# A change to a kernel

A Trainium2 kernel in Tile. Each change is traced through the code before it is run; then its result is given, and at the end why.

## The inputs

From the reference program:

~~~python
kernel_name = 'mk_conv_preact_d4_conv_nhwc128_a823c6'
~~~

The reference program's inputs, by name, type and shape:

~~~text
x: float32 [4, 56, 56, 128]
L0_conv_wq: float32 [128, 128]
L0_conv_bq: float32 [128]
L0_conv_wk: float32 [128, 128]
L0_conv_bk: float32 [128]
L0_conv_wv: float32 [128, 128]
L0_conv_bv: float32 [128]
L0_conv_wo: float32 [128, 128]
L0_conv_bo: float32 [128]
L0_conv_w1: float32 [128, 512]
L0_conv_b1: float32 [512]
L0_conv_w2: float32 [512, 128]
L0_conv_b2: float32 [128]
L0_conv_g1: float32 [128]
L0_conv_be1: float32 [128]
L0_conv_g2: float32 [128]
L0_conv_be2: float32 [128]
L1_conv_w_in: float32 [128, 512]
L1_conv_conv_w: float32 [3, 3, 1, 256]
L1_conv_conv_b: float32 [256]
L1_conv_w_xproj: float32 [256, 40]
L1_conv_w_dt: float32 [8, 256]
L1_conv_b_dt: float32 [256]
L1_conv_A_log: float32 [256, 16]
L1_conv_D_param: float32 [256]
L1_conv_ln_w: float32 [256]
L1_conv_ln_b: float32 [256]
L1_conv_w_out: float32 [256, 128]
L2_conv_kernel: float32 [3, 3, 128, 128]
L2_conv_bias: float32 [128]
L2_conv_offset_w: float32 [3, 3, 128, 18]
L2_conv_offset_b: float32 [18]
L3_conv_wq: float32 [128, 128]
L3_conv_bq: float32 [128]
L3_conv_wk: float32 [128, 128]
L3_conv_bk: float32 [128]
L3_conv_wv: float32 [128, 128]
L3_conv_bv: float32 [128]
L3_conv_wo: float32 [128, 128]
L3_conv_bo: float32 [128]
L3_conv_w1: float32 [128, 512]
L3_conv_b1: float32 [512]
L3_conv_w2: float32 [512, 128]
L3_conv_b2: float32 [128]
L3_conv_g1: float32 [128]
L3_conv_be1: float32 [128]
L3_conv_g2: float32 [128]
L3_conv_be2: float32 [128]
~~~

## The kernel

This version passes the check below. Parts that the changes do not touch are left out, as marked.

~~~python
import math
from contextlib import ExitStack
import numpy as np
import concourse.bass as bass
import concourse.tile as tile
from concourse import mybir
from concourse._compat import with_exitstack
F32 = mybir.dt.float32
F32R = mybir.dt.float32r
I32 = mybir.dt.int32
AF = mybir.ActivationFunctionType
ALU = mybir.AluOpType
AX = mybir.AxisListType
PSUM = bass.MemoryType.PSUM
DRAM = bass.MemoryType.DRAM
P = 128
HW = 56
# ... lines 18 to 21 left out
DK = P // NH
SCALE = 1.0 / math.sqrt(DK)
WS = 7
# ... lines 25 to 60 left out
    at, n = {}, 0
    for name, w in cols:
        at[name] = (n, w)
        n += w
    return at, n
class _Net:
# ... lines 67 to 93 left out
        self.xs = [wp.tile([P, L], F32, tag=f"x{i}", name=f"x{i}") for i in range(2)]
# ... lines 95 to 97 left out
        at, n = _offsets(COLS[layer])
# ... lines 99 to 156 left out
    def swin_prepare(self, layer):
        nc, w = self.nc, self.w[layer]
        boe = self.keep.tile([P, 1], F32, tag=f"boe_{layer}", name=f"boe_{layer}")
        with self.tc.tile_pool(name=f"prep_{layer}", bufs=1, space=PSUM) as ps:
            p = ps.tile([P, 512], F32, tag="mm", name="prep")
# ... lines 162 to 164 left out
    def window_pieces(self, wi):
        r0 = wi * WS + SHIFT
        cut = min(WS, HW - r0)
        rows = [(0, cut, r0)] + ([(cut, WS, 0)] if cut < WS else [])
        cc = HW - ((NWIN - 1) * WS + SHIFT)
        cols = [(0, NWIN - 1, 0, WS, SHIFT), (NWIN - 1, NWIN, 0, cc, HW - cc), (NWIN - 1, NWIN, cc, WS, 0)]
        for ra, rb, y in rows:
# ... lines 172 to 176 left out
    def windows(self, layer, x, x1, gn, sb, bank):
# ... lines 178 to 205 left out
        def keys(t):
            pk = later.pop(("k", t))[:, :BAND].rearrange("p (w k) -> p w k", k=n1)
            for h in range(NH):
                rows = slice(h * DK, (h + 1) * DK)
                nc.scalar.activation(kb[t % 2][rows, :, h, :], pk[rows], AF.Identity, bias=w["bk"][rows])
# ... lines 211 to 232 left out
        def normalize(t):
# ... lines 234 to 236 left out
            for j in range(2):
                rows = slice(64 * j, 64 * j + 64)
                nc.gpsimd.tensor_tensor(pz[t % 2][rows, :, j, :n1], s[rows], d[rows, :, None].to_broadcast([64, ng, n1]), ALU.mult)
# ... lines 240 to 248 left out
        def weigh(t):
            at, v = later.pop(("at", t)), later.pop(("v", t))
            po = bank("pwo")
            for r in range(NPR):
                for h in range(NH):
                    rows = slice(h * DK, (h + 1) * DK)
                    nc.tensor.matmul(po[rows, r * P : (r + 1) * P], lhsT=v[:, r * P + h * DK : r * P + (h + 1) * DK], rhs=at[:, r, h * P : (h + 1) * P], start=True, stop=True)
# ... lines 256 to 264 left out
    def attention(self, layer, b, x1, oT, sb):
# ... lines 266 to 284 left out
        with tc.manual_schedule():
# ... lines 286 to 297 left out
            def maxima_out(i, bank, tb):
# ... lines 299 to 301 left out
                ng = tb.tile([P, 2, NH], F32, tag="ng", name="ng")
                nc.vector.tensor_reduce(ng[:, :nb], mx[:, i : i + nb], AX.X, ALU.max, negate=True)
                yield
                n4 = tb.tile([P, 2, P], F32, tag="n4", name="n4")
# ... lines 306 to 313 left out
                hi = tb.tile([P, 2 * P], F32R, tag="hi", name="hi")
# ... lines 315 to 317 left out
            with tc.tile_pool(name="ap_sb", bufs=2) as tb, tc.tile_pool(name="ap_ps", bufs=8, space=PSUM) as ps:
                bank = lambda name: ps.tile([P, 512], F32, tag="mm", name=name)
                of_windows = self.windows(layer, x, x1, self.group_norm(b, tb, bank), tb, bank)
                self.table_of_both()
                ln = {}
                def center(c):
                    (pc,) = self.ln_center([x1[:, part((c + 3) % NCK)]], bank)
                    sq = tb.tile([P, 2, CH], F32, tag="ln_sq", name="ln_sq")
# ... lines 326 to 398 left out
                rows = [maxima_out(i, bank, tb) for i in (0, 2)]
                for _ in range(3):
                    for r in rows:
                        next(r)
            with tc.tile_pool(name="at_sb", bufs=2) as tb, tc.tile_pool(name="at_ps", bufs=2, space=PSUM) as ps:
                bank = lambda name: ps.tile([P, 512], F32, tag="mm", name=name, bufs=7)
# ... lines 405 to 407 left out
                def maxima(h, short):
# ... lines 409 to 421 left out
                    while undone and all(not t or t[0][0] >= undone[0] + size[undone[0]] for t in todo):
                        outs.append(maxima_out(undone.pop(0), bank, tb))
# ... lines 424 to 440 left out
                def score(g, h):
# ... lines 442 to 445 left out
                    if (g, p) not in es:
                        es[g, p] = tb.tile([P, 2, CH], F32, tag="e", name="e", bufs=12)
                    nc.tensor.matmul(t[:, :CH], lhsT=ks[head(h), k * KB : (k + 1) * KB], rhs=qs[head(h), part(qc)], start=False, stop=True)
                    nc.scalar.activation(es[g, p][:nk, j, :], t[:nk, :CH], AF.Exp, scale=SCALE)
                def summed(g, p):
                    qc, k = divmod(g, NKB)
                    nk = min(KB, L - k * KB)
                    if k == 0:
                        if qc not in sums:
                            sums[qc] = tb.tile([P, NH, CH], F32, tag="es", name="es")
# ... lines 456 to 461 left out
                def values(g):
# ... lines 463 to 470 left out
                    if k in by_ones(qc):
                        pd = bank("pd")
                        ones(nk, src, pd)
                        if k == by_ones(qc)[0]:
                            m["rest"] = tb.tile([P, CH], F32, tag="rest", name="rest")
# ... lines 476 to 480 left out
                    if k == NKB - 1:
                        m["ou"] = tb.tile([P, CH], F32, tag="ou", name="ou", bufs=1)
# ... lines 483 to 497 left out
                for g in range(ng + 8):
# ... lines 499 to 504 left out
                    first = (2 * p, 2 * p + 1)
# ... lines 506 to 508 left out
                    if g < ng:
                        maxima(early_max, True)
                        maxima(late_max, False)
                        for h in first:
                            shifted(g, h)
                        for h in first:
                            score(g, h)
                        summed(g, p)
                    if g < ng:
# ... lines 518 to 520 left out
                        maxima(first[0], False)
                        score(g, late_max)
                        maxima(first[1], False)
# ... lines 524 to 532 left out
    def swin_attention(self, layer, b, s1):
# ... lines 534 to 536 left out
        with self.tc.tile_pool(name="sw2", bufs=1) as s2:
# ... lines 538 to 549 left out
    def mlp(self, layer, b, x1, oT, last, alone):
        nc, tc, w, x = self.nc, self.tc, self.w[layer], self.x_of(b)
        with tc.tile_pool(name="mlp", bufs=2) as sb, tc.tile_pool(name="mlp_ps", bufs=1, space=PSUM) as ps:
            bank = lambda name, tag="mm": ps.tile([P, 512], F32, tag=tag, name=name, bufs={"mm": 6 if alone else 2, "pc": 2 if alone else 1}[tag])
# ... lines 554 to 587 left out
                    nc.tensor.matmul(m["py", n][:, :CH], lhsT=w["w2"][:, f * P : (f + 1) * P], rhs=h[:, f, :], start=(f == 0), stop=(f == 3))
            def store(n):
                del m["h", n]
                nc.vector.scalar_tensor_tensor(x[:, cols(n)], m.pop(("py", n))[:, :CH], w["b2"], x2[:, cols(n)], ALU.add, ALU.add)
# ... lines 592 to 641 left out
    def mamba_conv(self, b, s1, made, alone):
# ... lines 643 to 645 left out
        with tc.tile_pool(name="mc", bufs=2, reuse_waits="tile") as sb, tc.tile_pool(name="mc_ps", bufs=1, space=PSUM) as ps:
            bank = lambda name, tag="mm": ps.tile([P, 512], F32, tag=tag, name=name, bufs={"mm": 6 if alone else 2, "pc": 2 if alone else 1}[tag])
# ... lines 648 to 654 left out
            def diagonals():
                for i in range(KK):
                    nc.vector.tensor_scalar_mul(dg[:, i, :], self.ident, w["conv_w"][:, i : i + 1])
# ... lines 658 to 688 left out
            def rows(c):
                m["px", c] = bank("px")
                for j in range(2):
                    nc.tensor.matmul(m["px", c][:NX, :CH], lhsT=w["w_xproj"][:, j * NX : (j + 1) * NX], rhs=xa[:, j, part(c)], start=(j == 0), stop=(j == 1))
            def rows_out(c):
                m["xd", c] = sb.tile([NX, CH], F32, tag="xd", name="xd", bufs=3)
# ... lines 695 to 726 left out
                    f(c, *args)
                    return True
            def both(c, ks):
                taps(c, ks)
                conv(c, ks)
            normed(0)
            normed(1)
            for c in range(2):
                inputs(c)
                inputs_out(c)
                yield 1.8
            diagonals()
            normed(2)
            for c in range(NCK + 3):
                if do(delta, c - 2):
                    yield 1.7
                do(silu, c - 1)
                do(delta_out, c - 2)
                do(normed, c + 3)
                do(one_more, c - 3)
                if do(inputs, c + 2):
                    yield 1.8
                do(inputs_out, c + 2)
                if do(both, c, range(0, 3)):
                    yield 2.6
                if do(rows, c - 1):
                    yield 1.7
                do(rows_out, c - 1)
                if do(both, c, range(3, 6)):
                    yield 2.6
                do(logarithm, c - 3)
                do(exponential, c - 2)
                if do(both, c, range(6, KK)):
                    yield 2.6
                do(step_sizes, c - 3)
    def direction(self, t, d, r, n):
        a = t.rearrange("p j (h w) -> p j h w", w=HW)
        if d % 2 == 1:
            a = a.rearrange("p j h w -> p j w h")
        if d < 2:
            return a[:, :, r : r + n, :]
        return a[:, :, HW - r - n : HW - r, :][:, :, ::-1, ::-1]
    def mamba_scan(self, b, xa, ya, s1):
        nc, tc, w = self.nc, self.tc, self.w["L1"]
        A = self.A.rearrange("p (j n) -> p j n", n=NST)
        dmask, halves = self.w["C"]["dmask"][:TK, :], self.w["C"]["halves"][:YR, :]
        with tc.tile_pool(name="ms", bufs=2, reuse_waits="tile") as sb, tc.tile_pool(name="ms_ps", bufs=2, space=PSUM, reuse_waits="tile") as ps, tc.manual_schedule():
            carry = sb.tile([P, 2, 4, NST, 2], F32, tag="carry", name="carry", bufs=1)
            nc.vector.memset(carry, 0.0)
            das = [sb.tile([P, 2, NST, RW], F32, tag=f"da{i}", name=f"da{i}", bufs=1) for i in range(3)]
            for da in das:
                nc.gpsimd.memset(da[:, :, :, 0:2], 0.0)
            x2 = sb.tile([64 + NX, SC], F32R, tag="x2", name="x2", bufs=1)
            nc.gpsimd.memset(x2.bitcast(F32), 0.0)
            made, plan, soon = {}, {}, {}
            def at(t, f, plan=plan):
                plan.setdefault(t, []).append(f)
            def bank(name):
                return ps.tile([P, 512], F32, tag="mm", name=name)
            def chunk(c):
                m = made["c", c] = {}
                first = 32 * c
                def load():
                    m["xd"] = sb.tile([NX, SC], F32, tag="xd", name="xd", bufs=1)
                    nc.sync.dma_start(m["xd"], self.xd_d[b][:, c * SC : (c + 1) * SC])
                    m["dl"] = sb.tile([P, 2, SC], F32, tag="dl", name="dl")
                    nc.sync.dma_start(m["dl"], self.dl_d[b][:, :, c * SC : (c + 1) * SC])
                def split(k):
                    return k.rearrange("k (s t) -> k s t", t=TB)
                def high():
                    m["xs"] = sb.tile([NX, SC // TB, 4, TB], F32, tag="xs", name="xs", bufs=1)
                    m["xh"] = sb.tile([NX, SC], F32R, tag="xh", name="xh", bufs=1)
                    nc.scalar.copy(m["xh"], m["xd"])
                    for g in (0, 2):
                        nc.scalar.copy(m["xs"][:, :, g, :], split(m["xh"].bitcast(F32)))
                def low():
                    nc.gpsimd.tensor_tensor(m["xs"][:, :, 1, :], split(m["xd"]), split(m["xh"].bitcast(F32)), ALU.subtract)
                def low2():
                    nc.scalar.copy(m["xs"][:, :, 3, :], m["xs"][:, :, 1, :])
                def both():
# ... lines 807 to 816 stand in the diff
                src = made["c", s // 2]
                where = (s % 2) * 2 * HW
                def b_rows(r):
                    m["pb"] = bank("pbt")
                    for tb in range(2):
                        nc.tensor.transpose(
                            m["pb"][:TK, tb * NX : (tb + 1) * NX], src["xs"][:, (s % 2) * 4 + 2 * r + tb].rearrange("k g t -> k (g t)"), self.ident[:NX, :NX]
                        )
                def b_diag(r, tb):
                    t = m[r, tb] = sb.tile([TK, NST, TB], F32R, tag="dgb", name="dgb", bufs=6)
                    nc.vector.tensor_tensor(
                        t,
                        m["pb"][:TK, tb * NX + DTR : tb * NX + DTR + NST][:, :, None].to_broadcast([TK, NST, TB]),
                        dmask[:, None, :].to_broadcast([TK, NST, TB]),
                        ALU.mult,
                    )
                def c_spread(k):
                    if k == 0:
                        m["cb"] = sb.tile([P, NST, 2 * HW], F32, tag="cb", name="cb")
                    m["pc", k] = bank("pcb")
                    for i in range(4):
                        r = DTR + NST + 4 * k + i
                        nc.tensor.matmul(
                            m["pc", k][:, i * 2 * HW : (i + 1) * 2 * HW], lhsT=self.ident2[:, r : r + 1].to_broadcast([64 + NX, P]), rhs=x2[:, where : where + 2 * HW],
                            start=True, stop=True,
# ... lines 842 to 855 stand in the diff
                first = 8 * g - 15
                src = made["c", s // 2]
                dl = lambda: src["dl"][:, j, (s % 2) * 2 * HW : (s % 2 + 1) * 2 * HW].rearrange("p (r t) -> p r t", t=HW)
                flat = lambda t: t.rearrange("p d s g t -> p (d s) g t")
                def mult(d):
                    if d == 0:
                        made["du", s] = sb.tile([P, 2, 4, 2 * HW], F32, tag="du", name="du", bufs=1)
                    rows = src["dl"][:, :, (s % 2) * 2 * HW : (s % 2 + 1) * 2 * HW].rearrange("p j (r t) -> p j r t", t=HW)
                    nc.gpsimd.tensor_tensor(made["du", s][:, :, d, :].rearrange("p j (r t) -> p j r t", t=HW), rows, self.direction(xa, d, 2 * s, 2), ALU.mult)
                def decays(n):
                    m["da"] = das[g % 3]
                    for n in (n, n + 1):
                        nc.scalar.activation(m["da"][:, :, n, 2:], dl(), AF.Exp, scale=A[:, j, n : n + 1])
                def high():
                    m["dh"] = sb.tile([P, 4, 4, 4, TB], F32R, tag="dh", name="dh", bufs=1)
                    du = made["du", s][:, j].rearrange("p d (s t) -> p (d s) t", t=TB)
                    nc.scalar.copy(flat(m["dh"])[:, :, 0:2, :], du[:, :, None, :].to_broadcast([P, 16, 2, TB]))
                def low():
                    du = made["du", s][:, j].rearrange("p d (s t) -> p (d s) t", t=TB)
                    nc.gpsimd.tensor_tensor(flat(m["dh"])[:, :, 2, :], du, flat(m["dh"])[:, :, 0, :].bitcast(F32), ALU.subtract)
                def low2():
                    nc.scalar.copy(flat(m["dh"])[:, :, 3, :], flat(m["dh"])[:, :, 2, :].bitcast(F32))
                def turn(i):
                    m["pt", i] = bank("pt")
                    for d in range(4):
                        nc.tensor.transpose(m["pt", i][:TK, d * P : (d + 1) * P], m["dh"][:, d, i].bitcast(F32).rearrange("p g t -> p (g t)"), self.ident)
                def keep(i):
                    m["ut", i] = sb.tile([TK, 4, P], F32R, tag="ut", name="ut", bufs=6)
                    nc.scalar.copy(m["ut", i].rearrange("k d c -> k (d c)"), m.pop(("pt", i))[:TK, :])
                for d in range(4 * (1 - j)):
                    at(first - 2 + 2 * d, lambda d=d: mult(d))
                for i in range(8):
                    at(first + 5 + i, lambda i=i: decays(2 * i), soon)
                at(first + 5, high)
                at(first + 6, low)
                at(first + 8, low2)
                for i in range(4):
                    at(first + 10 + i, lambda i=i: keep(i))
                    at(first + 9 + i, lambda i=i: turn(i))
            units = [(g, r, d) for g in range(HW) for r in range(2) for d in range(4)]
            nu = len(units)
            banks, pairs, sums, backs = {}, {}, {}, {}
            def inputs(u):
                g, r, d = units[u]
                pu = ps.tile([P, 1024], F32, tag="dbu", name="dbu")
                pu = pu[:, 512 - UW // 2 : 512 + UW // 2].rearrange("p (n t) -> p n t", n=NST)
                for tb in range(2):
                    for h in range(2):
                        nc.tensor.matmul(
                            pu[:, 8 * h : 8 * h + 8, 2 + tb * TB : 2 + (tb + 1) * TB],
                            lhsT=made[g]["ut", 2 * r + tb][:, d, :],
                            rhs=made["r", g // 2][r, tb][:, 8 * h : 8 * h + 8, :].rearrange("k n t -> k (n t)"),
                            start=True,
                            stop=True,
                        )
                banks[u] = pu
            def inject(u):
                g, r, d = units[u]
                nc.scalar.copy(banks[u][:, :, 0:2], carry[:, g % 2, d])
            def scan(u):
                g, r, d = units[u]
                if d % 2 == 0:
                    pairs[u // 2] = sb.tile([P, 2, NST, RW], F32, tag="hs", name="hs", bufs=3)
                flat = lambda t: t.rearrange("p n t -> p (n t)")
                nc.vector.tensor_tensor_scan(flat(pairs[u // 2][:, d % 2]), flat(made[g]["da"][:, r]), flat(banks.pop(u)), 0.0, ALU.mult, ALU.add)
            def save(u):
                g, r, d = units[u]
                nc.scalar.copy(carry[:, g % 2, d], pairs[u // 2][:, d % 2, :, HW:])
            def weigh(u):
                g, r, d = units[u]
                hs = pairs[u // 2][:, d % 2, :, 2:]
                nc.gpsimd.tensor_tensor(hs, hs, made["r", g // 2]["cb"][:, :, r * HW : (r + 1) * HW], ALU.mult)
            def add_up(u):
                q, e = divmod(u, 2)
                if e == 0:
                    sums[q] = ps.tile([P, 512], F32, tag="yt", name="yt")
                hs = pairs[q][:, e].rearrange("p (n m) t -> p n (m t)", m=2)
                for n in range(NST // 2):
                    nc.tensor.matmul(
                        sums[q][:YR, e * P : (e + 1) * P], lhsT=hs[:, n, :], rhs=self.ident,
                        start=(n == 0), stop=(n == NST // 2 - 1), is_transpose=True,
                    )
                if e == 1:
                    pairs.pop(q)
            def sum_out(q):
                backs[q] = sb.tile([YR, 2, P], F32, tag="ys", name="ys", bufs=9)
                nc.scalar.copy(backs[q].rearrange("r e c -> r (e c)"), sums.pop(q)[:YR, : 2 * P])
            def back(s, e):
                pb = made["pb", s, e] = bank("pyb")
                for d in range(2):
                    for j in range(2):
                        for r in range(2):
                            t, n = backs[4 * (2 * s + j) + 2 * r + e], (2 * d + j) * 2 + r
                            nc.tensor.matmul(pb[:, n * HW : (n + 1) * HW], lhsT=t[:, d, :], rhs=halves, start=True, stop=True)
            def back_add(s, d):
                pb = made["pb", s, d // 2][:, 4 * HW * (d % 2) : 4 * HW * (d % 2 + 1)].rearrange("p (j r t) -> p j r t", j=2, t=HW)
                yv = self.direction(ya, d, 2 * s, 2)
                nc.vector.tensor_tensor(yv, yv, pb, ALU.add)
# ... lines 954 to 962 stand in the diff
                        at(t, lambda s=s, d=d: back(s, d // 2))
                    at(t + 1 + d % 2, lambda s=s, d=d: back_add(s, d))
            for u in range(-32, nu + 9):
                if 0 <= u - 1 < nu:
                    save(u - 1)
                if 0 <= u + 1 < nu:
                    inputs(u + 1)
                for f in soon.pop(u, ()):
                    f()
                if 0 <= u - 1 < nu:
                    weigh(u - 1)
                if 0 <= u < nu:
                    scan(u)
                    if u + 1 < nu:
                        inject(u + 1)
                elif u == -1:
                    inject(0)
                if 0 <= u - 3 < nu:
                    add_up(u - 3)
                if 0 <= u - 4 < nu and u % 2 == 1:
                    sum_out((u - 5) // 2)
                for f in plan.pop(u, ()):
                    f()
            assert not plan and not soon
    def mamba_out(self, b, ya, gn):
        nc, tc, w, x = self.nc, self.tc, self.w["L1"], self.x_of(b)
        with tc.tile_pool(name="mo", bufs=2) as sb, tc.tile_pool(name="mo_ps", bufs=8, space=PSUM) as ps, tc.manual_schedule():
            bank = lambda name: ps.tile([P, 512], F32, tag="mm", name=name)
            part = lambda c: slice(c * CH, (c + 1) * CH)
            m = {}
            def mean(c):
                pm = m["pm", c] = bank("pm")
                for j in range(2):
                    nc.tensor.matmul(pm[:, :CH], lhsT=self.center[2][1], rhs=ya[:, j, part(c)], start=(j == 0), stop=(j == 1))
            def less(c):
                pm = m.pop(("pm", c))
                xc = m["xc", c] = sb.tile([P, 2, CH], F32, tag="xc", name="xc", bufs=4)
                sq = m["sq", c] = sb.tile([P, 2, CH], F32, tag="sq", name="sq")
                for j in range(2):
                    nc.vector.tensor_add(xc[:, j, :], pm[:, :CH], ya[:, j, part(c)])
                for j in range(2):
                    nc.scalar.activation(sq[:, j, :], xc[:, j, :], AF.Square)
            def tokens(c):
                m["xg", c] = sb.tile([P, CH], F32, tag="xg", name="xg2")
                self.gn_apply(m["xg", c], x[:, part(c)], gn)
            def gate(c):
                xg = m.pop(("xg", c))
                z = m["z", c] = sb.tile([P, 2, CH], F32, tag="z", name="z", bufs=3)
                for j in range(2):
                    pz = bank("pz")
                    nc.tensor.matmul(pz[:, :CH], lhsT=w["w_in"][:, (2 + j) * P : (3 + j) * P], rhs=xg, start=True, stop=True)
                    nc.scalar.activation(z[:, j, :], pz[:, :CH], AF.Silu)
            def spread(c):
                sq, pv = m.pop(("sq", c)), bank("ln_pv")
                for j in range(2):
                    nc.tensor.matmul(pv[:, :CH], lhsT=self.all1, rhs=sq[:, j, :], start=(j == 0), stop=(j == 1))
                rs = m["rs", c] = sb.tile([P, CH], F32, tag="rs", name="rs")
                self.table_of_both()
                self.one_over_root(rs, pv[:, :CH], 0.5 / P)
            def scale(c):
                xc, rs = m["xc", c], m.pop(("rs", c))
                nc.vector.tensor_mul(xc, xc, rs[:, None, :].to_broadcast([P, 2, CH]))
                for j in range(2):
                    nc.scalar.activation(xc[:, j, :], xc[:, j, :], AF.Identity, bias=w["ln_b"][:, j : j + 1], scale=w["ln_w"][:, j : j + 1])
            def gated(c):
                xc = m["xc", c]
                nc.vector.tensor_mul(xc, xc, m.pop(("z", c)))
            def out(c):
                xc = m.pop(("xc", c))
                po = m["po", c] = bank("pmo")
                for j in range(2):
                    nc.tensor.matmul(po[:, :CH], lhsT=w["w_out"][:, j * P : (j + 1) * P], rhs=xc[:, j, :], start=(j == 0), stop=(j == 1))
            def store(c):
                nc.vector.tensor_add(x[:, part(c)], x[:, part(c)], m.pop(("po", c))[:, :CH])
                self.stats(b, c)
            def do(f, c):
                if 0 <= c < NCK:
                    f(c)
            tokens(0)
            for c in range(-1, NCK + 1):
# ... lines 1043 to 1051 left out
    def deform_prepare(self):
        nc, tc = self.nc, self.tc
        self.tables = [self.dpool.tile([TR * TR + 1, 2 * P], F32, tag=f"tab{b}", name=f"tab{b}") for b in range(self.B)]
        with tc.tile_pool(name="zeros", bufs=1, side="right") as sb:
# ... lines 1056 to 1062 left out
    def deform(self, b):
# ... lines 1064 to 1068 left out
        tiles = -(-L // P)
# ... lines 1070 to 1072 left out
        with tc.tile_pool(name="df", bufs=1, side="right") as s1, tc.tile_pool(name="df_ps", bufs=1, space=PSUM, side="right") as s1x:
# ... lines 1074 to 1090 left out
            with tc.tile_pool(name="dc", bufs=1, side="right") as sb, tc.tile_pool(name="dc_ps", bufs=3, space=PSUM, side="right") as ps:
                bank = lambda name: ps.tile([P, 512], F32, tag="mm", name=name)
# ... lines 1093 to 1115 left out
                of = sb.tile([P, 2, CH], F32, tag="of", name="of")
# ... lines 1117 to 1120 left out
                for g in range(2):
                    n = min(4, NCK - 4 * g)
                    rows = slice(32 * g, min(HW, 32 * g + 32))
                    nc.vector.tensor_copy(gp[:, 1 + rows.start : 1 + rows.stop, 1 : 1 + HW], gv[:, rows, :])
                base = w["base"]
                for g in range(2):
# ... lines 1127 to 1159 left out
                    both = lambda t: t[:, 2 * ns.start : 2 * ns.stop]
                    nc.vector.tensor_scalar(both(pos), both(pos), -1.0, float(HW), ALU.max, ALU.min)
                    nc.vector.tensor_copy(both(fi), both(pos))
                    nc.vector.tensor_copy(both(fl), both(fi))
                    nc.vector.tensor_tensor(both(up), both(fl), both(pos), ALU.is_gt)
                    nc.vector.tensor_sub(both(fl), both(fl), both(up))
                    fl2 = both(fl).rearrange("q (n s) -> q n s", s=2)
# ... lines 1167 to 1171 left out
                    nc.vector.tensor_sub(both(fr[:, 1, :]), both(pos), both(fl))
                    nc.vector.tensor_scalar(both(fr[:, 0, :]), both(fr[:, 1, :]), -1.0, 1.0, ALU.mult, ALU.add)
# ... lines 1174 to 1178 left out
            with tc.tile_pool(name="dg", bufs=2, side="right") as sb, tc.tile_pool(name="dg_ps", bufs=1, space=PSUM, side="right") as ps:
# ... lines 1180 to 1209 left out
                    nc.tensor.matmul(made[c][:, :m], lhsT=w["kernel"][:, n * P : (n + 1) * P], rhs=turned[c, j][:, k, :m], start=(n == 0), stop=(n == KK - 1))
# ... lines 1211 to 1321 left out
        at, n = _offsets(cols)
# ... lines 1323 to 1345 left out
~~~

## The check

Each version is built for the chip and then run in the instruction-level simulator with its race detector on. The run must end, and the outputs must be finite and agree with the reference within bounds. A version can fail by a data race, a semaphore race, a deadlock, NaN or inf, wrong values, a read of memory that it has not written, or a refusal by the build. The simulator fills memory that was never written with NaN and refuses most reads of bytes that still belong to an earlier tile. Tile gives a tile its slot at its first write; tiles of one tag take their slots in the order in which the code first writes them, while other ready work may be reordered; a deadlock over slots is found when the kernel is built. The race detector takes semaphore waits and drains, with what follows from them, as order. Queue order serves between TensorE's matmuls and transposes, except in the row-tile case below; on another engine it does not order a compute instruction's write after an earlier compute instruction's read, whatever the distance. It also counts as data races, when nothing orders them, two engines on one PSUM bank and 32-partition quadrant, reads included; two matmuls from different row tiles of one tiling mode into one bank and quadrant; and two Pool instructions in which different Q7 cores both read or both write the same 16 partitions, the cores being counted from each operand's start partition. A wait on an engine's compute instruction covers its earlier compute instructions. Most reads of SBUF or PSUM bytes last written under another tensor's name are refused, padding included.

## Change 1, to the kernel above

~~~diff
--- before.py
+++ after.py
@@ -807,10 +807,10 @@
                     nc.scalar.copy(x2[:NX], m["xd"])
                     nc.scalar.copy(split(x2[64 : 64 + NX]), m["xs"][:, :, 1, :])
                 at(first - 32, load)
-                at(first - 22, high)
-                at(first - 20, low)
-                at(first - 18, low2)
-                at(first - 14, both)
+                at(first - 17, high)
+                at(first - 15, low)
+                at(first - 13, low2)
+                at(first - 12, both)
             def rows(s):
                 m = made["r", s] = {}
                 first = 16 * s
@@ -842,14 +842,16 @@
                         )
                 def c_out(k):
                     nc.scalar.copy(m["cb"][:, 4 * k : 4 * k + 4, :].rearrange("p n t -> p (n t)"), m.pop(("pc", k))[:, : 8 * HW])
-                for r in range(2):
-                    t = first - 16 + 9 * r
-                    at(t, lambda r=r: b_rows(r))
-                    for tb in range(2):
-                        at(t + 1 + tb, lambda r=r, tb=tb: b_diag(r, tb))
+                def diagonals():
+                    for r in range(2):
+                        t = first - 7 + 5 * r
+                        at(t, lambda r=r: b_rows(r))
+                        for tb in range(2):
+                            at(t + 1 + tb, lambda r=r, tb=tb: b_diag(r, tb))
                 for k, t in enumerate((-10, -9, -2, -1)):
                     at(first + t + 1, lambda k=k: c_out(k))
                     at(first + t, lambda k=k: c_spread(k))
+                return diagonals
             def inputs_of(g):
                 s, j = divmod(g, 2)
                 m = made[g] = {}
@@ -954,9 +956,10 @@
             for s in range(HW // 2):
                 if s % 2 == 0:
                     chunk(s // 2)
-                rows(s)
+                diagonals = rows(s)
                 for g in (2 * s, 2 * s + 1):
                     inputs_of(g)
+                diagonals()
                 for d in range(4):
                     t = 16 * s + 19 + 3 * (d // 2)
                     if d % 2 == 0:
~~~

### Trace

1. The hunks, in order.
   - Chunk offsets: `high` moves from -22 to -17, `low` from -20 to -15, `low2` from -18 to -13, `both` from -14 to -12. They touch `xd`, `xh`, `xs` (one slot each) and the fixed tile `x2`.
   - `rows`: `b_rows` moves from first-16+9r to first-7+5r, and each `b_diag` follows by one and two steps. They touch PSUM tag `mm` (two slots), `dgb` (six slots) and `xs`. Registration moves into a returned closure `diagonals`.
   - Driver loop: `diagonals()` is called after the two `inputs_of` calls, so its callbacks come later within a shared step.

2. Python scoping. `diagonals` has its own local `t` and `r`. The lambdas bind `r=r` and `tb=tb`, and `first`, `b_rows` and `b_diag` belong to that call of `rows`. Each call is made inside its own `s` iteration, so no closure sees a later `first`. The earliest new time is -17 for c=0 and -7 for s=0. The loop starts at -32, and for s=27 the last diagonal is at 432, below 457. `assert not plan and not soon` therefore holds for the moved callbacks.

3. Chunk chain, c=0: `load` at -32, `high` at -17, `low` at -15, `low2` at -13, `both` at -12. The first read of `x2` is `c_spread(0)` of s=0 at -10. The first transpose of `xs` is at -7. All four groups of `xs` are written by then: 0 and 2 by `high`, 1 by `low`, 3 by `low2`. Every read follows its writer in program order, under the same tile. No read of unwritten bytes arises here.

4. Does the new `high` take `xs` while the old chunk is still needed? For c=0, odd s=1 has first=16, so `b_rows(0)` is at 9 and `b_rows(1)` at 14. `high` of c=1 is at 32-17=15. In general these are 32c+14 and 32c+15. The last reader precedes the first write of the next tile by one step, so the single slot can be released. The margin is thin but sufficient. The old margin was also one step (9 and 10).

5. `xd`: `load` of c+1 is at 32c, and the last reader, `both` of c, is at 32c-12. `xh` is written at -17 and last read by `low` at -15. `x2`: chunk c is read by `c_spread` of odd s up to 32c+15, and `both` of c+1 writes at 32c+20. The overwrite comes after the last use, so the values are right, and Tile records the write-after-read dependency.

6. `dgb` producers against consumers. At step u, `inputs(u + 1)` is issued before the plan callbacks. Unit 16s (r=0) is issued at 16s-1; its diagonals are at 16s-6 and 16s-5. Unit 16s+4 (r=1) is issued at 16s+3; its diagonals are at 16s-1 and 16s. The dictionary entries exist and the tiles are written in time.

7. `dgb` slots: four tiles per s, six slots. The r=0 tiles of s+1 are written at 16s+10 and 16s+11. They need the r=1 tiles of s-1 gone, whose last use is at 16s-2. The r=1 tiles of s+1 are written at 16s+15 and 16s+16. They need the r=0 tiles of s gone, whose last `inputs` is for unit 16s+11, issued at 16s+10. Both pairs have room.

8. The `mm` tag is the real risk: two slots shared by `pbt`, `pcb`, `pt` and `pyb`. Program order under `tc.manual_schedule()` must never need a third. One period, in steps past 16s:
   - `pt` of the odd g: written at 2, 3, 4, 5, each kept one step later.
   - `pyb`: 3 to 5 and 6 to 8.
   - `pcb` of s+1: 6, 7, 14, 15, each copied out one step later.
   - `pbt` of s+1: 9 to 11, and now 14 to 16.
   - `pt` of g=2s+2: 10, 11, 12, 13, each kept one step later.

9. Steps 9 to 11. At 9 only `pbt` is live, since `pcb` and `pyb` ended at 8. At 10 `pt` 0 makes two. At 11 the registration order is `keep(0)`, `turn(1)`, then `b_diag(0,1)`. Does `turn(1)` now need the slot still held by `pbt`? `keep(0)` has just freed the slot of `pt` 0. Strict rotation would pick the other slot, but Tile allocates slots from a free pool. The freed slot serves.

10. Steps 14 to 16. At 13 `pt` 3 is live. At 14, `rows` registered first: `c_spread(2)` makes two. Next comes `keep(3)` from `inputs_of(2s+2)`, which frees one. Then `b_rows(1)` from `diagonals` makes two. With registration left inside `rows`, `b_rows(1)` would precede `keep(3)` and be a third; the deferred call closes that. At 15: `c_out(2)` frees one, `c_spread(3)` takes it beside `pbt`, and `b_diag(1,0)` reads. At 16: `c_out(3)` and `b_diag(1,1)` empty both. The next allocation is at 18.

11. The rest of the period, steps 2 to 8. The old first `pbt` at 0 to 2 is gone, so pressure there only falls. At 6: `pyb`, then `keep(3)` of the odd g, then `c_spread(0)`, again at most two. The first period (from -10 for s=0) and the last only lack tiles.

12. `m["pb"]` is overwritten by `b_rows(1)` at first-2, after `b_diag(0,1)` at first-5, so no diagonal reads the wrong bank.

13. PSUM sharing: the Trainium skill's PSUM page says two engines on one bank and quadrant collide. Both transposes into `pbt` precede its VectorE reads through the tile's dependency, and slot reuse waits for the last reader. A `pcb` matmul with another row span enters a reused bank only after the former tile's reader, which itself waited on TensorE. No unordered pair appears.

14. Operands, dtypes and engines of every moved instruction are unchanged, and no tile grows, so neither space nor legality is affected. `low` on GpSimd keeps operands starting at partition 0.

15. Weighing: no fault was found. The riskiest new access is the write of `pbt` by `b_rows(1)` at first-2, beside `c_spread(2)` and `pt` 3. It is closed by `diagonals()` standing after `inputs_of(g)`, which puts `keep(3)` ahead of it. The second is `high` one step after the last transpose of `xs`, closed by 32c+14 < 32c+15. The forecast is that the version passes.

Verdict before the run: it passes the check (chance of passing: 93 in 100).

### Result

The version passed the check. It also gave the right result on a Trainium2 chip.

## Why change 1 passed

A near version deadlocked:

~~~text
DeadlockException: Deadlock detected!
Tile xd_9777 (needed by I-9778, InstDMACopy from kernel.py::791) is waiting for a slot of tag 'xd' (without tag= or offset=, a tile's tag is its name) of pool 'ms' (bufs=1); all of that tag's slots are held by xd_8875.
Tile xs_9127 (needed by I-9130, InstTensorCopy from kernel.py::801) is waiting for a slot of tag 'xs' (without tag= or offset=, a tile's tag is its name) of pool 'ms' (bufs=1); all of that tag's slots are held by xs_8749.
Tile pt_9185 (needed by I-9186, InstMatmult from kernel.py::883) is waiting for a slot of tag 'mm' of pool 'ms_ps' (bufs=2); all of that tag's slots are held by pt_9120, pt_9156.
[cut]
~~~

From that version to this one:

~~~diff
--- before.py
+++ after.py
@@ -808,8 +808,8 @@
                     nc.scalar.copy(split(x2[64 : 64 + NX]), m["xs"][:, :, 1, :])
                 at(first - 32, load)
-                at(first - 22, high)
-                at(first - 20, low)
-                at(first - 18, low2)
-                at(first - 14, both)
+                at(first - 17, high)
+                at(first - 15, low)
+                at(first - 13, low2)
+                at(first - 12, both)
             def rows(s):
                 m = made["r", s] = {}
~~~

The tight place is the single slot of tag `xs`. For chunk c, the last reader of the old tile is `b_rows(1)` of odd s. With `t = first - 7 + 5 * r` it is issued at 32c+14. `high` of the next chunk first writes the new tile at 32c+15, because of `at(first - 17, high)`.

The near version has the moved diagonals but keeps `at(first - 22, high)`, so that write is issued at 32c+10, four steps before the last transpose. The message says so: `xs_9127` waits, with its only slot held by `xs_8749`.

The rest closes the cycle. `pt_9120`, made just before `xs_9127`, and `pt_9156` hold both `mm` slots. Their `keep` copies at steps 11 and 12 stand behind the stuck ScalarE copy. `pt_9185` therefore waits on TensorE, and the releasing transpose at 14 stands behind it. `xd_9777` is the load of chunk c+2, waiting in turn for the readers of `xd_8875`, the load of chunk c+1 (likely).

The deciding rule, from the message and the stated slot rule, is that the old tile's last reader must not stand, through the engines' queues, behind the next tile's first write. Issuing that reader first ensures this, as long as neither it nor anything it waits for needs a release that stands behind that write. A later reader on a queue that is not blocked can still free the slot: `pt_9156`, `turn(1)` of step 11, got its slot although `b_diag(0, 1)`, the last reader of the `pbt` that held it, is issued after it. Before the change, 9 against 10 protected it.

The trace in hindsight. The forecast was right. Step 4 decided it, with 14 against 15, and the near run confirms that this order matters. Step 10 has one false claim: "`b_rows(1)` would precede `keep(3)` and be a third". Registered inside `rows`, `b_rows(1)` precedes `c_spread(2)` as well, so it would be the second beside `pt` 3 and `c_spread(2)` the third. Nor does step 8's rule that program order must never need a third hold as stated: a third tile waits, and it deadlocks only if the release stands behind it. In that variant `keep(3)` on ScalarE could still free a slot for `c_spread(2)` (inferred), so the deferred call is not shown to be needed. That variant is not run. The other counts hold when recomputed. Step 15 ranks `mm` above `xs`; the near version broke first at `xs`, with `mm` only part of the cycle. The pass settles that two `mm` slots and six `dgb` slots suffice.

To carry over. When readers of a single-slot tile are moved later in a hand-written schedule, compute the last read of the old tile and the first write of the next over one period, and check that the read is still issued first.
